# A change to a kernel

A Trainium2 kernel in raw Bass. Each change is traced through the code before it is run; then its result is given, and at the end why.

## The inputs

The reference program's inputs, by name, type and shape:

~~~text
x: float32 [3125, 256]
src: int32 [100000]
dst: int32 [100000]
edge_weight: float32 [100000]
L0_gnn_wq: float32 [256, 256]
L0_gnn_bq: float32 [256]
L0_gnn_wk: float32 [256, 256]
L0_gnn_bk: float32 [256]
L0_gnn_wv: float32 [256, 256]
L0_gnn_bv: float32 [256]
L0_gnn_ws: float32 [256, 256]
L0_gnn_bs: float32 [256]
L0_gnn_we: float32 [1, 1]
L0_gnn_be: float32 [1]
L0_gnn_g1: float32 [256]
L0_gnn_b1: float32 [256]
L0_gnn_g2: float32 [256]
L0_gnn_b2: float32 [256]
L0_gnn_w_ff1: float32 [256, 512]
L0_gnn_b_ff1: float32 [512]
L0_gnn_w_ff2: float32 [512, 256]
L0_gnn_b_ff2: float32 [256]
L0_ffn_router_w: float32 [32, 256]
L0_ffn_router_b: float32 [32]
L0_ffn_W1: float32 [32, 256, 64]
L0_ffn_b1: float32 [32, 64]
L0_ffn_W2: float32 [32, 64, 256]
L0_ffn_b2: float32 [32, 256]
~~~

## The kernel

This version passes the check below. Parts that the changes do not touch are left out, as marked.

~~~python
import concourse.bass as bass
from concourse import mybir
from contextlib import ExitStack
F32 = mybir.dt.float32
F32R = mybir.dt.float32r
BF16 = mybir.dt.bfloat16
I32 = mybir.dt.int32
U32 = mybir.dt.uint32
ALU = mybir.AluOpType
ACT = mybir.ActivationFunctionType
AX = mybir.AxisListType.X
N, D, E = 3125, 256, 100000
# ... lines 13 to 17 left out
P = 128
TILE = 125
NT = N // TILE
KH = D // P
CHUNK = 128
SUB = 2
PC = 8
PP = 98
EROW = PC * CHUNK
# ... lines 27 to 39 left out
SLOTS = NG * GROUP
SBLK = SLOTS // P
LO = 128
ROW = NT * LO
DIST = 5
TABW = 2 * CHUNK + 3 * CHUNK // 2
BIG = 1e30
# ... lines 47 to 51 left out
MJ = MB // 2
# ... lines 53 to 58 left out
SCH = [(c, min(512, ROW - c)) for c in range(0, ROW, 512)]
TRG = [(g, min(4, NT - g)) for g in range(0, NT, 4)]
class Order:
    def __init__(self, eng, sem, per=None):
        self.eng, self.sem, self.per, self.base, self.n = eng, sem, per, 0, 0
    def begin(self, t):
        self.base, self.n = t * self.per, 0
    def end(self):
        assert self.n == self.per, (self.n, self.per)
    def __call__(self, ins, mark=None):
        ins.then_inc(self.sem, 1)
        self.n += 1
        self.eng.wait_ge(self.sem, self.base + self.n)
        if mark is not None:
            self.eng.sem_inc(mark, 1)
def gnn_moe(nc, x, src, dst, edge_weight, wq, bq, wk, bk, wv, bv, ws, bs, we, be, g1, b1, g2, b2,
            w_ff1, b_ff1, w_ff2, b_ff2, router_w, router_b, W1, eb1, W2, eb2, out):
    ctx = ExitStack()
    with ctx:
        def sb(name, shape, dt=F32):
            return ctx.enter_context(nc.sbuf_tensor(name, shape, dt))
        def sem(name):
            return ctx.enter_context(nc.semaphore(name))
        def sem2(name):
            return [sem(name + "0"), sem(name + "1")]
        edge_tab = nc.dram_tensor("edge_tab", [NC, TABW], F32)
        term_rows = nc.dram_tensor("term_rows", [3, SLOTS * SUB, CHUNK], BF16)
        dist_dram = nc.dram_tensor("dist_dram", [DIST, LO], BF16)
# ... lines 87 to 93 stand in the diff
        step_col = sb("step_col", [P, SBLK])
        win_col = sb("win_col", [P, NW // TILE])
# ... lines 96 to 98 left out
        before = sb("before", [P, P])
        node_id = sb("node_id", [P, NT])
        wq_sb = sb("wq_sb", [P, KH, D])
        wk_sb = sb("wk_sb", [P, KH, D])
# ... lines 103 to 116 left out
        row = {k: v[0] for k, v in rows.items()}
        with nc.sbuf_tensor("kT", [P, KH, NT, LO], F32) as kT, nc.sbuf_tensor("tables", [P, KH * ROW], F32) as tables:
            pass
# ... lines 120 to 129 stand in the diff
            at[0] += cols
            assert at[0] <= ARENA, at[0]
            return arena[0:rows_, at[0] - cols:at[0]]
        step_space = at[0]
        w_e, neg_e = view(EROW, PP), view(EROW + 1, PP)
# ... lines 135 to 151 left out
        diag_c, diag_e = s_diag.rearrange("p (b e) -> p b e", b=PS), e_diag.rearrange("p (b e) -> p b e", b=4)
        c_row = view(SLOTS)
# ... lines 154 to 160 stand in the diff
        STAGES = 4
# ... lines 162 to 178 stand in the diff
            for d in shape:
                n *= d
            v = view(n)
# ... lines 182 to 184 left out
        gT, x1T, xfT = two(FF // P, TILE), two(KH, TILE), two(KH, TILE)
        x1c, xf = two(D), two(D)
# ... lines 187 to 194 stand in the diff
        ES, AHEAD, FILL = 8, 5, 6
        EVEN = TILE // 16 * 16
        w1s = V_buf[:, 0:2 * ES * KH * HID].rearrange("p (s c) -> p s c", s=2 * ES)
        w2s = V_buf[:, 2 * ES * KH * HID:2 * ES * (KH * HID + W2_ROW)].rearrange("p (s c) -> p s c", s=2 * ES)
# ... lines 199 to 204 left out
        from_row, to_row = view(MJ).bitcast(U32), view(MJ).bitcast(U32)
# ... lines 206 to 210 left out
        cidx = sb("cidx", [P, SUB, SBLK], U32)
# ... lines 212 to 219 left out
        st1 = wv_sb[0:TILE, 0, 0:6 * NT].rearrange("p (t c) -> p t c", c=6)
        small_at = [0]
        def small(cols):
            small_at[0] += cols
            return wk_sb[0:TILE, 0, small_at[0] - cols:small_at[0]]
        st2, st3 = (small(2 * 6).rearrange("p (s c) -> p s c", s=2) for _ in range(2))
        mv2, mv3 = (small(2 * 2).rearrange("p (s c) -> p s c", s=2) for _ in range(2))
        minus_half = sb("minus_half", [TILE, 1])
        rs2, rs3 = small(2), small(2)
        mean, rstd = sb("mean", [TILE, NT]), sb("rstd", [TILE, NT])
# ... lines 230 to 235 stand in the diff
        XLOADS = 5
        (pads_set, dst_in, edges_in, scal_in, kv_params_in, params_in, pool_ord, consts_set, dist_in, ws_set,
         ones_set) = (sem(n) for n in (
            "pads_set", "dst_in", "edges_in", "scal_in", "kv_params_in", "params_in", "pool_ord", "consts_set",
            "dist_in", "ws_set", "ones_set"))
        dve_mark, pool_mark = sem("dve_mark"), sem("pool_mark")
        dve_ord, diag_set, rows_bc, dist_set = sem("dve_ord"), sem("diag_set"), sem("rows_bc"), sem("dist_set")
        guard_set, val_set, tab_stored = sem("guard_set"), sem("val_set"), sem("tab_stored")
# ... lines 244 to 250 stand in the diff
        excluded, xb_set = sem("excluded"), sem("xb_set")
        h_ready, hT_ps, hT_ready, kq_ps, vs_ps, k_ready, q_ready, vs_ready = (sem(n) for n in (
            "h_ready", "hT_ps", "hT_ready", "kq_ps", "vs_ps", "k_ready", "q_ready", "vs_ready"))
        q_stored = sem2("q_stored")
        rows_in = sem2("rows_in")
        dist_done, x_ready, y_ready, prod_done, sum_ord, sums_ready = (sem(n) for n in (
            "dist_done", "x_ready", "y_ready", "prod_done", "sum_ord", "sums_ready"))
        stored = [sem(f"stored{q}") for q in range(STAGES)]
        q_in, a_in = sem2("q_in"), sem2("a_in")
        k_hi_set, k_split, q_hi_set, q_split = (sem(n) for n in ("k_hi_set", "k_split", "q_hi_set", "q_split"))
        (gidx_set, s_ready, s_used, nmax_set, e_ready, p_ready, front_ord, tr_ready, pt_ready, attn_done, o_used, back_ord,
         x1_ready) = (sem(n) for n in (
            "gidx_set", "s_ready", "s_used", "nmax_set", "e_ready", "p_ready", "front_ord", "tr_ready", "pt_ready",
            "attn_done", "o_used", "back_ord", "x1_ready"))
        (x1s_set, x1n_set, x1b_set, x2s_set, x2_set) = (sem(n) for n in ("x1s_set", "x1n_set", "x1b_set", "x2s_set", "x2_set"))
        st2_set, mv2_set, rs2_set, st3_set, mv3_set, rs3_set = (sem(n) for n in (
            "st2_set", "mv2_set", "rs2_set", "st3_set", "mv3_set", "rs3_set"))
        (x1c_set, x1T_ps, x1T_set, f1_ps, g_set, f2_ps, y2_used, xf_set, xfc_set, xfT_ps, xfT_set, lg_ps,
         lg_set) = (sem(n) for n in (
            "x1c_set", "x1T_ps", "x1T_set", "f1_ps", "g_set", "f2_ps", "y2_used", "xf_set", "xfc_set", "xfT_ps", "xfT_set",
            "lg_ps", "lg_set"))
        (w_made, hot_set, ranks_ps, own_set, placed, ids_ps, rows_set, rows_stored, ones_row, xsT_ps, xsT_set,
# ... lines 273 to 292 stand in the diff
                front(2 * i + 1, 1, i)
                back(2 * i, 0, i)
                front(2 * i + 2, 0, i + 1)
                back(2 * i + 1, 1, i)
# ... lines 297 to 309 left out
        def pipeline(eng, *stages, n=NT, per=2):
            most = max(lag for _, lag in stages)
            begin = -(-(most + per + 1) // per)
            end = n // per
            def at_time(i, r):
                for step, lag in stages:
                    c = r - lag
                    if not (isinstance(i, int) and not 0 <= per * i + c < n):
                        step(per * i + c, c % per, i + c // per)
            for t in range(per * begin):
                at_time(t // per, t % per)
            with eng.Fori(begin, end) as i:
                for r in range(per):
                    at_time(i, r)
            for t in range(per * end, n + most):
                at_time(t // per, t % per)
# ... lines 326 to 352 left out
        def wait_from(eng, s, value):
            if not (isinstance(value, int) and value <= 0):
                eng.wait_ge(s, value)
# ... lines 356 to 375 left out
        def _(sp):
            for i in range(XLOADS):
                c = slice(i * NT // XLOADS, (i + 1) * NT // XLOADS)
                for rows_ in (slice(0, EVEN), slice(EVEN, TILE)):
                    sp.dma_start(V[rows_, c, :], x_t[rows_, c, :]).then_inc(nodes_in[i], 16)
            sp.wait_ge(pads_set, 3)
            whole = E // EROW
            cut = whole // 16 * 16
            for ap, dram, s in ((di, dst, dst_in), (w_e, edge_weight, edges_in), (si, src, edges_in)):
                v = dram[0:whole * EROW].rearrange("(p j) -> p j", j=EROW)
                sp.dma_start(ap[0:cut, 0:EROW], v[0:cut, :]).then_inc(s, 16)
                sp.dma_start(ap[cut:whole, 0:EROW], v[cut:whole, :]).then_inc(s, 16)
                sp.dma_start(ap[whole:whole + 1, 0:E - whole * EROW], dram[whole * EROW:E].unsqueeze(0)).then_inc(s, 16)
# ... lines 389 to 395 left out
            sp.wait_ge(code_set, 1)
            sp.wait_ge(val_set, 1)
# ... lines 398 to 404 stand in the diff
                                 ).then_inc(terms_stored, 16)
            def load_rows(n, s):
                sp.dma_start(dist_rows[2:DIST, s, :], term_rows.ap().rearrange("c i e -> c (i e)")[
                    :, bass.ds(n * LOADW, LOADW)]).then_inc(rows_in[s], 16)
            sp.wait_ge(terms_stored, 16 * SUB * SBLK)
            load_rows(0, 0)
            load_rows(1, 1)
# ... lines 412 to 422 stand in the diff
                    load_rows(2 * i + j // LOADG + 2, j // LOADG)
                sp.wait_ge(sums_ready, g + 1)
                sp.dma_start(adj_v[:, bass.ds(g * GROUP, GROUP), :],
                             stage[0:TILE, j % STAGES, :, :]).then_inc(stored[j % STAGES], 16)
            turns(sp, put)
            for t in range(2, 4):
# ... lines 429 to 439 stand in the diff
                    sp.dma_start(x_all[rows_, c, :], x_t[rows_, c, :]).then_inc(nodes_in[i], 16)
            def put_rows(t, s, u):
                sp.wait_ge(xf_set, t + 1)
                sp.dma_start(rows_t[:, bass.ds(t, 1), 0:D].rearrange("p t d -> p (t d)"), node_tile(xf_all, t)).then_inc(rows_stored, 16)
                sp.dma_start(rows_t[:, bass.ds(t, 1), D:2 * D].rearrange("p t d -> p (t d)"), node_tile(x1, t)).then_inc(rows_stored, 16)
# ... lines 445 to 447 left out
            for j in range(MJ):
                s = j % ES
                if j >= ES:
                    sp.wait_ge(o_ps, j - ES + 1)
                expert = sp.value_load(own_i[2 * j:2 * j + 1, 0:1], min_val=0, max_val=NEXP - 1)
                sp.dma_start(w1s[:, 2 * s, :], w1_v[:, bass.ds(expert, 1), :].rearrange("p e c -> p (e c)")
                             ).then_inc(w_in[s], 16)
                sp.dma_start(w2s[0:XROW, 2 * s, :], w2_v[:, bass.ds(expert, 1), :].rearrange("r e c -> r (e c)")
                             ).then_inc(w_in[s], 16)
            for s in range(ES):
                sp.wait_ge(out_done[s], 16 * (MJ // ES))
        @block.gpsimd
        def _(pool):
            nc.gpsimd.memset(ident[:, :], 0.0).then_inc(pool_ord, 1)
            nc.gpsimd.memset(before[:, :], 1.0).then_inc(pool_ord, 1)
            nc.gpsimd.iota(node_id[:, :], [[TILE, NT]], base=1, channel_multiplier=1,
                           allow_small_or_imprecise_dtypes=True).then_inc(consts_set, 1)
            pool.wait_ge(pool_ord, 2)
            nc.gpsimd.affine_select(out=ident[:, :], in_=ident[:, :], compare_op=ALU.not_equal, fill=1.0, base=0,
                                    pattern=[[-1, P]], channel_multiplier=1).then_inc(consts_set, 1)
            nc.gpsimd.memset(ones[:, :], 1.0).then_inc(consts_set, 1)
            nc.gpsimd.iota(iota_c[:, :], [[1, PS], [PS, PP]], base=0, channel_multiplier=0,
                           allow_small_or_imprecise_dtypes=True).then_inc(consts_set, 1)
            nc.gpsimd.iota(iota_row[:, :], [[1, P]], base=0, channel_multiplier=0,
                           allow_small_or_imprecise_dtypes=True).then_inc(consts_set, 1)
            nc.gpsimd.iota(step_col[:, :], [[P, SBLK]], base=0, channel_multiplier=1,
                           allow_small_or_imprecise_dtypes=True).then_inc(consts_set, 1)
            nc.gpsimd.iota(win_col[:, :], [[TILE, NWB]], base=0, channel_multiplier=1,
# ... lines 476 to 481 stand in the diff
                d = ws_sb[:, k, k * P:(k + 1) * P]
                nc.gpsimd.tensor_tensor(d, d, ident[:, :], ALU.add).then_inc(ws_set, 1)
# ... lines 484 to 487 left out
            for b in range(SBLK):
# ... lines 489 to 495 stand in the diff
            pool.wait_ge(q_stored[0], 16 * (NT // 2 + 1))
            pool.wait_ge(q_stored[1], 16 * (NT // 2))
# ... lines 498 to 501 left out
            def fetch(t, s, u):
# ... lines 503 to 509 stand in the diff
                nc.gpsimd.indirect_dma_start(
                    A_sb[0:TILE, s, :], None, adj.ap()[0:early_rows if isinstance(t, int) and t < 2 else SLOTS * WIN, :],
                    bass.IndirectOffsetOnAxis(ap=gidx[0:TILE, s:s + 1], axis=0)).then_inc(a_in[s], 16)
            each(pool, fetch)
            def ffn_offset(t, s, u):
                pool.wait_ge(x1c_set, t + 1)
                pool.sem_inc(pool_mark, 1)
                nc.gpsimd.tensor_tensor(node_tile(x1, t), node_tile(x1, t), row["bf2"][0:TILE, :], ALU.add).then_inc(x1b_set, 1)
            def norm_offset(t, s, u):
# ... lines 519 to 521 left out
                nc.gpsimd.tensor_tensor(node_tile(x_all, t), node_tile(x_all, t), row["b2"][0:TILE, :], ALU.add).then_inc(xb_set, 1)
# ... lines 523 to 539 left out
            for j in range(-AHEAD, MJ):
                g = j + AHEAD
                if g < MJ:
# ... lines 543 to 549 stand in the diff
                                                 ys[:, j % ES, :], None, bounds_check=N - 1, oob_is_err=False
                                                 ).then_inc(out_done[j % ES], 16)
        @block.scalar
        def _(act):
# ... lines 554 to 558 left out
            act.wait_ge(consts_set, NCONST)
            nc.scalar.mul(bqs_col[:, :], bq_col[:, :], SCALE).then_inc(q_ready, 1)
            act.wait_ge(stats_set, 1)
            def n_norm(t, s, u):
                wait_from(act, hT_ps, t - 1)
                nc.scalar.activation(h[:, s, :], node_tile(V, t), ACT.Identity, bias=nmr[:, bass.ds(t, 1)],
                                     scale=rstd[:, bass.ds(t, 1)]).then_inc(h_ready, 1)
            def n_front(t, s, u):
                act.wait_ge(hT_ps, t + 1)
                wait_from(act, vs_ps, t - 1)
                nc.scalar.copy(hT[:, s, :, :], bank[2 + s][:, 0:KH * TILE].rearrange("p (k t) -> p k t", k=KH)).then_inc(hT_ready, 1)
            def n_back(t, s, u):
# ... lines 571 to 577 left out
                wait_from(act, q_stored[s], 16 * u)
                for m in range(KH):
                    ins = nc.scalar.activation(qs[:, s, m, :], bank[4 + s][:, (KH + m) * TILE:(KH + m + 1) * TILE], ACT.Identity,
                                               bias=bqs_col[:, m:m + 1], scale=SCALE)
# ... lines 582 to 591 stand in the diff
                step(2 * i + 1, 1, i, i + 1)
            act.wait_ge(stats_set, 2)
            with act.Fori(1, KV_FIRST) as i:
# ... lines 595 to 609 left out
            def query_parts(t, s, u):
                act.wait_ge(q_in[s], 16 * (u + 1))
                wait_from(act, s_ready, len(SCH) * (t - 1))
                nc.scalar.copy(q_hi[:, s, :, :], qT[:, s, :, :]).then_inc(q_hi_set, 1)
            act.wait_ge(terms_stored, 16 * SUB * SBLK)
            def columns(g, j, i):
# ... lines 616 to 618 left out
                for k in range(GC):
                    i = g * GC + k
                    ins = nc.scalar.activation(Ys[:, q, k, :], bank[2 + s][:, k * LO:(k + 1) * LO], ACT.Relu,
                                               scale=nval_tab[:, bass.ds(i, 1)])
                ins.then_inc(y_ready, 1)
            turns(act, columns)
# ... lines 625 to 632 stand in the diff
                nc.scalar.copy(k_hi[:, :, j, :], kT[:, :, j, :]).then_inc(k_hi_set, 1)
# ... lines 634 to 643 stand in the diff
                            act.wait_ge(nmax_set, t_next + 1)
                        exps(t_next, 1 - s, g - 1)
                if t_next is not None:
                    exps(t_next, 1 - s, len(SCH) - 1)
            assert len(TRG) == len(SCH)
            act.wait_ge(k_ready, NT)
            act.wait_ge(sums_ready, NG)
            for t in range(2):
# ... lines 652 to 657 stand in the diff
            for t in range(2):
                weights(t, t, t + 1, 0)
            with act.Fori(1, NT // 2 - 1) as i:
# ... lines 661 to 665 left out
            def f_pick(t, s, u):
                act.wait_ge(x1n_set, t + 1)
                wait_from(act, x1T_ps, t - 1)
                nc.scalar.copy(x1c[0:TILE, s, :], node_tile(x1, t)).then_inc(x1c_set, 1)
            def f_copy(t, s, u):
                act.wait_ge(x1T_ps, t + 1)
                wait_from(act, f1_ps, t - 1)
                nc.scalar.copy(x1T[:, s, :, :], bank[s][:, 0:KH * TILE].rearrange("p (k t) -> p k t", k=KH)).then_inc(x1T_set, 1)
# ... lines 674 to 720 left out
        def _(dve):
# ... lines 722 to 748 left out
            def st_tile(st, t):
                return st[:, bass.ds(t, 1), :].rearrange("p t c -> p (t c)")
# ... lines 751 to 758 left out
            for part in ((0,), range(1, XLOADS)):
# ... lines 760 to 763 left out
                t0, t1 = part[0] * NT // XLOADS, (part[-1] + 1) * NT // XLOADS
# ... lines 765 to 847 left out
                od(V_.tensor_copy(c_row[:, c:c + n], bank[c // 512][:, 0:n]))
            od(V_.memset(keep_tab[:, 0:1], 0.0))
# ... lines 850 to 856 stand in the diff
            dve.wait_ge(tab_set, SBLK)
            dve.wait_ge(terms_stored, 16 * SUB * SBLK)
            def query_rest(t, s, u):
                dve.wait_ge(q_hi_set, t + 1)
                V_.tensor_tensor(q_lo[:, s, :, :], qT[:, s, :, :], q_hi[:, s, :, :].bitcast(F32), ALU.subtract).then_inc(q_split, 1)
# ... lines 862 to 871 left out
            def sums(g, j, i):
# ... lines 873 to 875 left out
                for k in range(GROUP):
# ... lines 877 to 885 left out
                    else:
                        ins = V_.scalar_tensor_tensor(stage[0:TILE, q, k, :], prev,
                                                      keep_tab[0:TILE, bass.ds(g * GROUP + k, 1)], ps, ALU.mult, ALU.add)
                    ins.then_inc(sum_ord if k < GROUP - 1 else sums_ready, 1)
                    if not (isinstance(i, int) and i == TURNS - 1 and j > BODY - STAGES):
# ... lines 891 to 897 stand in the diff
                j = slice(c // LO, (c + n) // LO)
                dve.wait_ge(k_hi_set, b + 1)
                V_.tensor_tensor(k_lo[:, :, j, :], kT[:, :, j, :], k_hi[:, :, j, :].bitcast(F32), ALU.subtract).then_inc(k_split, 1)
            def exclude(t, s, u):
                dve.wait_ge(a_in[s], 16 * (u + 1))
                wait_from(dve, tr_ready, len(TRG) * (t - 1))
                V_.tensor_scalar(Z[0:TILE, s, :], A_sb[0:TILE, s, :], 0.0, -BIG, ALU.is_equal, ALU.mult).then_inc(excluded, 1)
            def guard(t, s, u):
                f_ord.begin(t)
                dve.wait_ge(excluded, t + 1)
                for b, (c, n) in enumerate(SCH):
                    dve.wait_ge(s_ready, len(SCH) * t + b + 1)
                    dve.sem_inc(dve_mark, 1)
                    V_.tensor_tensor_reduce(out=Z[0:TILE, s, c:c + n], in0=bank[b % 4][0:TILE, 0:n], in1=Z[0:TILE, s, c:c + n],
                                            scale=1.0, scalar=-BIG, op0=ALU.add, op1=ALU.max,
                                            accum_out=mx[:, b:b + 1]).then_inc(s_used, 1)
                dve.wait_ge(s_used, len(SCH) * (t + 1))
# ... lines 915 to 937 stand in the diff
                query_rest(t, t, 0)
# ... lines 939 to 956 stand in the diff
                v = node_tile(x1, t)
                dve.wait_ge(x1s_set, t + 1)
                V_.scalar_tensor_tensor(v, v, rstd[:, bass.ds(t, 1)], row["b1"][0:TILE, :], ALU.mult, ALU.add).then_inc(x1n_set, 1)
            def y2_sum(t, s, u):
                dve.wait_ge(f2_ps, t + 1)
                dve.wait_ge(x1b_set, t + 1)
                V_.tensor_tensor(node_tile(x1, t), bank[4 + s][0:TILE, 0:D], node_tile(x1, t), ALU.add).then_inc(y2_used, 1)
            def y2_stats(t, s, u):
                dve.wait_ge(y2_used, t + 1)
                dve.sem_inc(dve_mark, 1)
                V_.bn_stats(st2[:, s, :], node_tile(x1, t)).then_inc(st2_set, 1)
            def y2_var(t, s, u):
                dve.wait_ge(st2_set, t + 1)
                dve.sem_inc(dve_mark, 1)
                V_.bn_aggr(mv2[:, s, :], st2[:, s, :]).then_inc(mv2_set, 1)
            def x2_scale(t, s, u):
                v = node_tile(x1, t)
                dve.wait_ge(rs2_set, 2 * t + 2)
                V_.scalar_tensor_tensor(v, v, mv2[:, s, 0:1], row["g2"][0:TILE, :], ALU.subtract, ALU.mult).then_inc(x2s_set, 1)
# ... lines 976 to 1075 left out
        def _(pe):
            mm = nc.tensor.matmul
# ... lines 1078 to 1163 left out
            def front(t, s, u):
                pe.wait_ge(q_split, t + 1)
                for b, (c, n) in enumerate(SCH):
                    ahead = len(SCH) - 4
                    wait_from(pe, s_used, len(SCH) * t + (b - 3 if b >= 4 else min(b + 1 - ahead, 0)))
                    if isinstance(t, int) and t == 0:
                        pe.wait_ge(k_split, b + 1)
                    j = slice(c // LO, (c + n) // LO)
                    parts = [(q, v, k) for k in range(KH) for q, v in ((q_hi, k_hi), (q_hi, k_lo), (q_lo, k_hi))]
                    for i, (q, v, k) in enumerate(parts):
                        ins = mm(bank[b % 4][0:TILE, 0:n], q[:, s, k, :], v[:, k, j, :].rearrange("p j l -> p (j l)"),
                                 start=(i == 0), stop=(i == len(parts) - 1))
# ... lines 1176 to 1190 stand in the diff
                    ins.then_inc(tr_ready, 1)
                    if g:
                        weigh(g - 1)
# ... lines 1194 to 1200 stand in the diff
                pe.wait_ge(x1c_set, t + 1)
                wait_from(pe, x1T_set, t - 1)
# ... lines 1203 to 1217 left out
            def r_tr(t, s, u):
# ... lines 1219 to 1221 left out
                transposed(xf[0:TILE, s, :] if picked else node_tile(xf_all, t), bank[6 + s]).then_inc(xfT_ps, 1)
# ... lines 1223 to 1237 left out
            for i in range(XLOADS):
                pe.wait_ge(placed, i + 1)
                for t in range(i * NT // XLOADS, (i + 1) * NT // XLOADS):
                    ins = mm(bank[4][:, 0:2 * MJ], in_slot[:, t, :], in_tile[:, t, :], start=(t == 0), stop=(t == NT - 1))
# ... lines 1242 to 1248 stand in the diff
                ins.then_inc(xsT_ps, 1)
            def e_1(j, s, u):
                pe.wait_ge(xsT_set, j + 1)
                pe.wait_ge(w_in[s], 64 * (u + 1))
# ... lines 1253 to 1288 left out
~~~

## The check

Each version is built for the chip and then run in the instruction-level simulator with its race detector on. The run must end, and the outputs must be finite and agree with the reference within bounds. A version can fail by a data race, a semaphore race, a deadlock, NaN or inf, wrong values, a read of memory that it has not written, or a refusal by the build. The simulator fills memory that was never written with NaN and refuses most reads of bytes that still belong to an earlier tile.

## Change 1, to the kernel above

~~~diff
--- before.py
+++ after.py
@@ -87,7 +87,8 @@
         adj = nc.dram_tensor("adj", [SLOTS * WIN, ROW], F32)
         rows_dram = nc.dram_tensor("rows_dram", [N, 2 * D], F32)
         w_dram = nc.dram_tensor("w_dram", [NEXP, XROW, W2_ROW], F32)
-        q_dram = nc.dram_tensor("q_dram", [NT, P, KH * TILE], F32)
+        q_dram = nc.dram_tensor("q_dram", [NT, P, KH * TILE + D], F32)
+        y_dram = nc.dram_tensor("y_dram", [N, D], F32)
         ident = sb("ident", [P, P])
         ones = sb("ones", [P, P])
         iota_row = sb("iota_row", [P, P])
@@ -120,10 +121,14 @@
         k_lo = sb("k_lo", [P, KH, NT, LO], F32R)
         k_hi = sb("k_hi", [P, KH, NT, LO], F32R)
         q_hi, q_lo = sb("q_hi", [P, 2, KH, TILE], F32R), sb("q_lo", [P, 2, KH, TILE], F32R)
-        V_buf = sb("V", [P, NT * D])
+        with nc.sbuf_tensor("V", [P, NT * D], F32) as V_buf, nc.sbuf_tensor("late", [P, NT * D], F32) as late:
+            pass
+        v_parts = sb("v_parts", [P, 2, NT * D], F32R)
         V = V_buf[0:TILE, :].rearrange("p (t d) -> p t d", d=D)
-        x1 = sb("x1", [TILE, NT, D])
+        x1 = kT[:, :, :, :].rearrange("p k j l -> p (k j l)")[0:TILE, :].rearrange("p (t d) -> p t d", d=D)
         ARENA = 19050
+        with (nc.sbuf_tensor("p_hi", [P, 2, 4, TILE], F32R) as p_hi, nc.sbuf_tensor("p_lo", [P, 2, 4, TILE], F32R) as p_lo):
+            pass
         arena = sb("arena", [P, ARENA])
         at = [0]
         def view(cols, rows_=P):
@@ -154,7 +159,10 @@
         code_tab, nval_tab = (tables[:, i * SLOTS * SUB:(i + 1) * SLOTS * SUB] for i in range(2))
         keep_tab = tables[:, 2 * SLOTS * SUB:2 * SLOTS * SUB + SLOTS]
         h = view(2 * D, TILE).rearrange("p (s d) -> p s d", s=2)
-        hT, qs = (view(2 * KH * TILE).rearrange("p (s k t) -> p s k t", s=2, k=KH) for _ in range(2))
+        hT = view(2 * KH * TILE).rearrange("p (s k t) -> p s k t", s=2, k=KH)
+        out_rows = view(2 * (KH * TILE + D)).rearrange("p (s c) -> p s c", s=2)
+        qs = out_rows[:, :, 0:KH * TILE].rearrange("p s (k t) -> p s k t", k=KH)
+        skip_out = out_rows[:, :, KH * TILE:KH * TILE + D]
         win_of = view(TILE, TILE)
         pick = view(WIN * TILE, TILE).rearrange("p (q m) -> p q m", q=WIN)
         at[0] = step_space
@@ -162,17 +170,19 @@
         Xs = view(STAGES * GC * TILE).rearrange("p (s k m) -> p s k m", s=STAGES, k=GC)
         Ys = view(STAGES * GC * LO).rearrange("p (s k l) -> p s k l", s=STAGES, k=GC)
         stage = view(STAGES * GROUP * LO).rearrange("p (s k l) -> p s k l", s=STAGES, k=GROUP)
+        sums_end = at[0]
         assert at[0] <= SBLK * SUB * TABW
         at[0] = SBLK * SUB * TABW
         LOADW = LOADG * GC * CHUNK
         dist_rows = view(LOADW)[0:DIST, :].bitcast(BF16).rearrange("p (s c) -> p s c", s=2)
         assert at[0] <= edges_end
         step_end = at[0]
-        at[0] = 0
-        PT = view(2 * NT * TILE).rearrange("p (s j d) -> p s j d", s=2, j=NT)
+        assert 2 * 2 * 4 * TILE <= sums_end
+        at[0] = sums_end
         Z = view(2 * ROW).rearrange("p (s c) -> p s c", s=2)
+        assert at[0] >= step_end
         A_sb = view(2 * ROW).rearrange("p (s c) -> p s c", s=2)
-        assert at[0] - 2 * ROW >= step_end
+        skip_in, y_out = (view(2 * D, TILE).rearrange("p (s c) -> p s c", s=2) for _ in range(2))
         at[0] = 0
         def two(*shape):
             n = 2
@@ -187,8 +197,7 @@
         x_all = tables[0:TILE, 0:NT * D].rearrange("p (t d) -> p t d", d=D)
         xf_all = x_all
         RT = NT * NEXP
-        k_flat = kT[:, :, :, :].rearrange("p k j l -> p (k j l)")
-        lg, work, hot32, total, upto, fresh = (k_flat[:, i * RT:(i + 1) * RT] for i in range(6))
+        lg, work, hot32, total, upto, fresh = (late[:, i * RT:(i + 1) * RT] for i in range(6))
         hot = hot32.bitcast(BF16)[:, 0:RT]
         by_tile = lambda ap: ap.rearrange("p (t e) -> p t e", e=NEXP)
         by_exp = lambda ap: ap.rearrange("p (e t) -> p e t", t=NT)
@@ -230,6 +239,7 @@
         var, dif = sb("var", [TILE, NT]), sb("dif", [TILE, NT])
         nmr = tables[0:TILE, KH * ROW - 7 * NT:KH * ROW - 6 * NT]
         mx, mxr, nmax, den, rden = (small(n) for n in (8, 1, 2, 2, 2))
+        den_parts = small(2 * len(SCH)).rearrange("p (s c) -> p s c", s=2)
         has = small(2)
         yt = ws_sb[0:TILE, 0, :]
         bank = [ctx.enter_context(nc.psum_tensor(f"bank{i}", [P, 512], F32)) for i in range(8)]
@@ -244,7 +254,7 @@
         terms_stored = sem("terms_stored")
         code_set, idx_set, rel_set, tabT_done, tab_set, keep_set = (sem(n) for n in (
             "code_set", "idx_set", "rel_set", "tabT_done", "tab_set", "keep_set"))
-        gath_in = [sem(f"gath_in{b}") for b in range(SBLK)]
+        slot_in = [sem(f"slot_in{b}") for b in range(SBLK)]
         last_set, spread_ps, arow_set = (sem(n) for n in ("last_set", "spread_ps", "arow_set"))
         stats_set = sem("stats_set")
         nodes_in = [sem(f"nodes_in{i}") for i in range(XLOADS)]
@@ -273,20 +283,28 @@
          hid_ps, hid_set, o_ps, ys_set) = (sem(n) for n in (
             "w_made", "hot_set", "ranks_ps", "own_set", "placed", "ids_ps", "rows_set", "rows_stored", "ones_row",
             "xsT_ps", "xsT_set", "hid_ps", "hid_set", "o_ps", "ys_set"))
-        xs_in, w_in, out_done = ([sem(f"{n}{q}") for q in range(ES)] for n in ("xs_in", "w_in", "out_done"))
+        w_in, out_done = ([sem(f"{n}{q}") for q in range(ES)] for n in ("w_in", "out_done"))
+        skip_got, y_stored = sem2("skip_got"), sem2("y_stored")
+        y_got = [sem(f"y_got{i}") for i in range(3)]
+        p_split = sem("p_split")
+        EDGE_ROWS = 16 * SUB
         NWB = NW // TILE
-        NCONST = 9
+        NCONST = 10
         x_t = x.rearrange("(t p) d -> p t d", p=TILE)
         rows_t = rows_dram.ap().rearrange("(t p) c -> p t c", p=TILE)
         w1_v = W1.rearrange("e (p k) h -> p e (k h)", k=KH)
         w2_v = w_dram.ap().rearrange("e r c -> r e c")
         adj_v = adj.ap().rearrange("(s d) (h l) -> (d h) s l", d=WIN, l=LO)
         q_v = q_dram.ap().rearrange("t p c -> p t c")
+        y_v = y_dram.ap().rearrange("(t p) d -> p t d", p=TILE)
         edge_tab_v = edge_tab.ap().rearrange("(p k) c -> p k c", k=PC)
         def node_tile(v, t):
             return v[:, bass.ds(t, 1), :].rearrange("p t d -> p (t d)")
         R_LAG = 7
         KV_FIRST = 7
+        Y_PARTS = ((0, 5), (5, 14), (14, NT - 2))
+        V_PARTS = [slice(i * NT // 5 * D, (i + 1) * NT // 5 * D) for i in range(5)]
+        assert SBLK == ES
         SPREAD_AT, ROWS_AT, COUNTS_AT = 4, 10, 11
         def skewed(eng, front, back, pause=None):
             def pair(i):
@@ -398,7 +416,7 @@
             for rows_ in (slice(0, cut), slice(cut, PP)):
                 sp.dma_start(edge_tab_v[rows_, :, :], tab_e[rows_, :, :]).then_inc(tab_stored, 16)
             for b in range(SBLK):
-                sp.wait_ge(gath_in[b], 16 * SUB)
+                sp.wait_ge(slot_in[b], 16 * SUB)
                 for u in range(SUB):
                     sp.dma_start(term_rows.ap().rearrange("c (i u) e -> i c u e", u=SUB)[b * P:(b + 1) * P, :, u, :],
                                  gath[:, b, u, 2 * CHUNK:TABW].bitcast(BF16).rearrange("p (c e) -> p c e", c=3)
@@ -412,11 +430,19 @@
             def load_q(t, s, u):
                 wait_from(sp, q_split, t - 1)
                 sp.dma_start(qT[:, s, :, :].rearrange("p k t -> p (k t)"),
-                             q_v[:, bass.ds(t, 1), :].rearrange("p t c -> p (t c)")).then_inc(q_in[s], 16)
+                             q_v[:, bass.ds(t, 1), 0:KH * TILE].rearrange("p t c -> p (t c)")).then_inc(q_in[s], 16)
+            def load_skip(t):
+                if t >= 2:
+                    sp.wait_ge(o_used, t - 1)
+                sp.dma_start(skip_in[:, t % 2, :], q_v[0:TILE, t, KH * TILE:KH * TILE + D]).then_inc(skip_got[t % 2], 16)
+            def store_y(t):
+                sp.wait_ge(x1_ready, t + 1)
+                sp.dma_start(y_v[:, t, :], y_out[:, t % 2, :]).then_inc(y_stored[t % 2], 16)
             sp.wait_ge(q_stored[0], 16 * (NT // 2 + 1))
             sp.wait_ge(q_stored[1], 16 * (NT // 2))
             for t in range(2):
                 load_q(t, t, 0)
+                load_skip(t)
             def put(g, j, i):
                 if j % LOADG == LOADG - 2 and not (isinstance(i, int) and i == TURNS - 1):
                     sp.wait_ge(dist_done, g + 2)
@@ -429,11 +455,18 @@
                 load_q(t, t % 2, t // 2)
                 for dst_ap, src_ap in w_parts[2 * (t - 2):2 * (t - 1)]:
                     sp.dma_start(dst_ap, src_ap, allow_slow_non_contiguous=True).then_inc(w_made, 16)
-            with sp.Fori(2, NT // 2) as i:
-                load_q(2 * i, 0, i)
-                load_q(2 * i + 1, 1, i)
-            load_q(NT - 1, 0, NT // 2)
+            load_q(4, 0, 2)
+            for t in range(NT - 2):
+                load_skip(t + 2)
+                store_y(t)
+                if t + 5 < NT:
+                    load_q(t + 5, (t + 5) % 2, (t + 5) // 2)
             sp.wait_ge(s_ready, len(SCH) * NT)
+            for i, (t0, t1) in enumerate(Y_PARTS):
+                for s in range(2):
+                    sp.wait_ge(y_stored[s], 16 * ((t1 + 1 - s) // 2))
+                for rows_ in (slice(0, EVEN), slice(EVEN, TILE)):
+                    sp.dma_start(x1[rows_, t0:t1, :], y_v[rows_, t0:t1, :]).then_inc(y_got[i], 16)
             for i in range(XLOADS):
                 c = slice(i * NT // XLOADS, (i + 1) * NT // XLOADS)
                 for rows_ in (slice(0, EVEN), slice(EVEN, TILE)):
@@ -476,6 +509,8 @@
                            allow_small_or_imprecise_dtypes=True).then_inc(consts_set, 1)
             nc.gpsimd.memset(kT[:, :, :, TILE:LO], 0.0).then_inc(consts_set, 1)
             nc.gpsimd.memset(minus_half[:, :], -0.5).then_inc(consts_set, 1)
+            pool.wait_ge(consts_set, NCONST - 1)
+            nc.gpsimd.memset(skip_out[TILE // 32 * 32:P, :, :], 0.0).then_inc(consts_set, 1)
             pool.wait_ge(kv_params_in, 16 * len(first_params))
             pool.wait_ge(consts_set, NCONST)
             for k in range(KH):
@@ -489,7 +524,7 @@
                 for u in range(SUB):
                     nc.gpsimd.indirect_dma_start(
                         gath[:, b, u, :], None, edge_tab.ap()[:, :],
-                        bass.IndirectOffsetOnAxis(ap=cidx[:, u, b:b + 1], axis=0)).then_inc(gath_in[b], 16)
+                        bass.IndirectOffsetOnAxis(ap=cidx[:, u, b:b + 1], axis=0)).then_inc(slot_in[b], 16)
             nc.gpsimd.memset(dist_rows[0:2, :, :], 1.0).then_inc(ones_set, 1)
             pool.wait_ge(arow_set, 1)
             pool.wait_ge(keep_set, 1)
@@ -503,7 +538,7 @@
                 if isinstance(t, int) and t == 2:
                     for q in range(STAGES):
                         pool.wait_ge(stored[q], 16 * (NG // STAGES))
-                wait_from(pool, p_ready, t - 1)
+                wait_from(pool, p_ready, len(SCH) * (t - 1))
                 nc.gpsimd.tensor_copy(gidx[0:TILE, s:s + 1], arow[0:TILE, bass.ds(t, 1)]).then_inc(gidx_set, 1)
                 pool.wait_ge(gidx_set, t + 1)
                 pool.sem_inc(pool_mark, 1)
@@ -543,7 +578,7 @@
                     if g >= ES:
                         pool.wait_ge(ys_set, g - ES + 1)
                     nc.gpsimd.indirect_dma_start(xs[:, g % ES, :], None, rows_dram.ap()[:, :],
-                                                 bass.IndirectOffsetOnAxis(ap=from_row[:, g:g + 1], axis=0)).then_inc(xs_in[g % ES], 16)
+                                                 bass.IndirectOffsetOnAxis(ap=from_row[:, g:g + 1], axis=0)).then_inc(slot_in[g % ES], 16)
                 if j >= 0:
                     pool.wait_ge(ys_set, j + 1)
                     nc.gpsimd.indirect_dma_start(out[:, :], bass.IndirectOffsetOnAxis(ap=to_row[:, j:j + 1], axis=0),
@@ -582,10 +617,10 @@
                 ins.then_inc(q_ready, 1)
                 act.wait_ge(vs_ps, t + 1)
                 nc.scalar.copy(node_tile(V, t), bank[6 + s][0:TILE, 0:D])
-                nc.scalar.copy(node_tile(x1, t), bank[6 + s][0:TILE, D:2 * D]).then_inc(vs_ready, 1)
+                nc.scalar.copy(skip_out[0:TILE, s, :], bank[6 + s][0:TILE, D:2 * D]).then_inc(vs_ready, 1)
                 act.wait_ge(q_ready, t + 2)
-                act.dma_start(q_v[:, bass.ds(t, 1), :].rearrange("p t c -> p (t c)"),
-                              qs[:, s, :, :].rearrange("p k t -> p (k t)")).then_inc(q_stored[s], 16)
+                act.wait_ge(vs_ready, t + 1)
+                act.dma_start(q_v[:, bass.ds(t, 1), :].rearrange("p t c -> p (t c)"), out_rows[:, s, :]).then_inc(q_stored[s], 16)
             step = staged(n_norm, n_front, n_back)
             def turn_of_nodes(i):
                 step(2 * i, 0, i, i)
@@ -625,8 +660,7 @@
             def exps(t, s, b):
                 c, n = SCH[b]
                 ins = nc.scalar.activation(Z[0:TILE, s, c:c + n], Z[0:TILE, s, c:c + n], ACT.Exp, bias=nmax[:, s:s + 1])
-                if b == len(SCH) - 1:
-                    ins.then_inc(e_ready, 1)
+                ins.then_inc(e_ready, 1)
             def key_parts(b):
                 c, n = SCH[b]
                 j = slice(c // LO, (c + n) // LO)
@@ -634,10 +668,9 @@
             def weights(t, s, t_next, u):
                 if not (isinstance(t, int) and t + 2 >= NT):
                     query_parts(t + 2, s, u + 1)
-                wait_from(act, attn_done, t - 1)
                 for g, (j, n) in enumerate(TRG):
                     act.wait_ge(tr_ready, len(TRG) * t + g + 1)
-                    nc.scalar.copy(PT[0:TILE, s, j:j + n, :], bank[4 + g % 2][0:TILE, 0:n * TILE].rearrange(
+                    nc.scalar.copy(p_hi[0:TILE, (s + g) % 2, 0:n, :], bank[4 + g % 2][0:TILE, 0:n * TILE].rearrange(
                         "p (n d) -> p n d", n=n)).then_inc(pt_ready, 1)
                     if t_next is not None and g:
                         if g == 1:
@@ -652,6 +685,9 @@
                 query_parts(t, t, 0)
             for b in range(len(SCH)):
                 key_parts(b)
+            act.wait_ge(vs_ready, NT)
+            for c in V_PARTS:
+                nc.scalar.copy(v_parts[0:TILE, 1, c], V_buf[0:TILE, c]).then_inc(k_hi_set, 1)
             act.wait_ge(nmax_set, 1)
             for b in range(len(SCH)):
                 exps(0, 0, b)
@@ -850,7 +886,7 @@
             V_.tensor_tensor(keep_tab[:, 1:SLOTS], c_row[:, 1:SLOTS], c_row[:, 0:SLOTS - 1],
                              ALU.subtract).then_inc(keep_set, 1)
             for b in range(SBLK):
-                dve.wait_ge(gath_in[b], 16 * SUB)
+                dve.wait_ge(slot_in[b], 16 * SUB)
                 codes = gath[:, b, :, 0:CHUNK]
                 V_.tensor_scalar_add(codes, codes, wneg[:, b:b + 1]).then_inc(rel_set, 1)
             dve.wait_ge(keep_set, 1)
@@ -891,7 +927,7 @@
                         one_hot(g + STAGES - 1, (q - 1) % STAGES, k)
             turns(dve, sums)
             f_ord = Order(dve, front_ord, 1)
-            b_ord = Order(dve, back_ord, 6)
+            b_ord = Order(dve, back_ord, 8)
             dve.wait_ge(params_in, 16 * len(params))
             def key_rest(b):
                 c, n = SCH[b]
@@ -915,23 +951,61 @@
                 f_ord(V_.tensor_reduce(mxr[:, :], mx[:, 0:len(SCH)], AX, ALU.max))
                 V_.tensor_scalar(nmax[:, s:s + 1], mxr[:, :], -1.0, SHIFT, ALU.mult, ALU.add).then_inc(nmax_set, 1)
                 f_ord.end()
-            def weigh(t, s, u):
-                dve.wait_ge(e_ready, t + 1)
-                V_.tensor_tensor_reduce(out=Z[0:TILE, s, :], in0=Z[0:TILE, s, :], in1=A_sb[0:TILE, s, :], scale=1.0,
-                                        scalar=0.0, op0=ALU.mult, op1=ALU.add, accum_out=den[:, s:s + 1]).then_inc(p_ready, 1)
+            def weigh(t, s, b):
+                c, n = SCH[b]
+                dve.wait_ge(e_ready, len(SCH) * t + b + 1)
+                V_.tensor_tensor_reduce(out=Z[0:TILE, s, c:c + n], in0=Z[0:TILE, s, c:c + n], in1=A_sb[0:TILE, s, c:c + n],
+                                        scale=1.0, scalar=0.0, op0=ALU.mult, op1=ALU.add,
+                                        accum_out=den_parts[:, s, b:b + 1]).then_inc(p_ready, 1)
+            def weight_rest(t, s, g):
+                j, n = TRG[g]
+                dve.wait_ge(pt_ready, len(TRG) * t + g + 1)
+                slot = (s + g) % 2
+                V_.tensor_tensor(p_lo[0:TILE, slot, 0:n, :], bank[4 + g % 2][0:TILE, 0:n * TILE].rearrange(
+                    "p (n d) -> p n d", n=n), p_hi[0:TILE, slot, 0:n, :].bitcast(F32), ALU.subtract).then_inc(p_split, 1)
+            def value_rest(i):
+                c = V_PARTS[i]
+                dve.wait_ge(k_hi_set, len(SCH) + i + 1)
+                V_.tensor_tensor(v_parts[0:TILE, 0, c], V_buf[0:TILE, c], v_parts[0:TILE, 1, c].bitcast(F32),
+                                 ALU.subtract).then_inc(k_split, 1)
+            def mix(t, s, u):
+                LAG = 2
+                for g in range(len(TRG)):
+                    weight_rest(t, s, g)
+                    if g >= LAG and not (isinstance(t, int) and t + 1 >= NT):
+                        weigh(t + 1, 1 - s, g - LAG)
+                    if g == LAG and not (isinstance(t, int) and t + 2 >= NT):
+                        query_rest(t + 2, s, u + 1)
+                if not (isinstance(t, int) and t + 1 >= NT):
+                    for b in range(len(SCH) - LAG, len(SCH)):
+                        weigh(t + 1, 1 - s, b)
+            def first_weigh(t, s, u):
+                if isinstance(t, int) and t == 0:
+                    for i in range(len(V_PARTS)):
+                        value_rest(i)
+                    for b in range(len(SCH)):
+                        weigh(0, 0, b)
             def back(t, s, u):
+                late_tile = isinstance(t, int) and t >= NT - 2
                 b_ord.begin(t)
-                dve.wait_ge(p_ready, t + 1)
+                dve.wait_ge(p_ready, len(SCH) * (t + 1))
+                b_ord(V_.tensor_reduce(den[:, s:s + 1], den_parts[:, s, :], AX, ALU.add))
                 b_ord(V_.tensor_scalar(has[:, s:s + 1], den[:, s:s + 1], 0.0, None, ALU.is_gt))
                 b_ord(V_.tensor_scalar_max(rden[:, s:s + 1], den[:, s:s + 1], 1e-37))
                 b_ord(V_.reciprocal(rden[:, s:s + 1], rden[:, s:s + 1]))
                 dve.wait_ge(attn_done, t + 1)
-                V_.scalar_tensor_tensor(yt[:, :], bank[6 + s][0:TILE, 0:D], rden[:, s:s + 1], node_tile(x1, t),
+                dve.wait_ge(skip_got[s], 16 * (u + 1))
+                b_ord(V_.scalar_tensor_tensor(yt[:, :], bank[6 + s][0:TILE, 0:D], rden[:, s:s + 1], skip_in[:, s, :],
+                                              ALU.mult, ALU.add))
+                V_.scalar_tensor_tensor(yt[:, :], bank[6 + s][0:TILE, D:2 * D], rden[:, s:s + 1], yt[:, :],
                                         ALU.mult, ALU.add).then_inc(o_used, 1)
                 dve.wait_ge(o_used, t + 1)
                 b_ord(V_.scalar_tensor_tensor(yt[:, :], row["bv"][0:TILE, :], has[:, s:s + 1], yt[:, :], ALU.mult, ALU.add))
-                b_ord(V_.tensor_tensor(node_tile(x1, t), yt[:, :], row["bs"][0:TILE, :], ALU.add), dve_mark)
-                b_ord(V_.bn_stats(st_tile(st1, t), node_tile(x1, t)))
+                if not late_tile:
+                    wait_from(dve, y_stored[s], 16 * u)
+                y = node_tile(x1, t) if late_tile else y_out[:, s, :]
+                b_ord(V_.tensor_tensor(y, yt[:, :], row["bs"][0:TILE, :], ALU.add), dve_mark)
+                b_ord(V_.bn_stats(st_tile(st1, t), y))
                 dve.sem_inc(x1_ready, 1)
                 b_ord.end()
             for t in range(2):
@@ -939,18 +1013,18 @@
             for b in range(len(SCH)):
                 key_rest(b)
             def early_statistics(t, s, u):
-                if isinstance(t, int) and t == NT - 1:
+                if isinstance(t, int) and t == NT - 3:
                     statistics(st1, 0, NT - 2)
-            def later_query_rest(t, s, u):
-                if not (isinstance(t, int) and t < 2):
-                    query_rest(t, s, u)
-            pipeline(dve, (guard, 1), (back, 3), (early_statistics, 2), (later_query_rest, 0), (weigh, 1), (exclude, 0))
+            pipeline(dve, (guard, 1), (first_weigh, 1), (mix, 2), (exclude, 0), (back, 2), (early_statistics, 2))
             od(V_.memset(hid[HID:XROW, :, :], 1.0))
             dve.sem_inc(ones_row, 1)
             def x1_scale(t, s, u):
                 v = node_tile(x1, t)
                 if isinstance(t, int) and t == 3:
                     statistics(st1, NT - 2, NT)
+                for i, (t0, t1) in enumerate(Y_PARTS):
+                    if isinstance(t, int) and t == min(t0, 13):
+                        dve.wait_ge(y_got[i], 32)
                 V_.scalar_tensor_tensor(v, v, mean[:, bass.ds(t, 1)], row["g1"][0:TILE, :], ALU.subtract, ALU.mult).then_inc(
                     x1s_set, 1)
             def x1_offset(t, s, u):
@@ -1176,15 +1250,22 @@
                     ins.then_inc(s_ready, 1)
             def back(t, s, u):
                 wait_from(pe, o_used, t - 1)
-                pe.wait_ge(p_ready, t + 1)
                 def weigh(g):
                     j0, n = TRG[g]
-                    pe.wait_ge(pt_ready, len(TRG) * t + g + 1)
+                    pe.wait_ge(p_split, len(TRG) * t + g + 1)
+                    slot = (s + g) % 2
                     for j in range(j0, j0 + n):
-                        ins = mm(bank[6 + s][0:TILE, 0:D], PT[0:TILE, s, j, :], V[:, j, :], start=(j == 0), stop=(j == NT - 1))
+                        c = slice(j * D, (j + 1) * D)
+                        whole = (bank[6 + s][0:TILE, 0:2 * D], p_hi[0:TILE, slot, j - j0, :], v_parts[0:TILE, :, c])
+                        rest = (bank[6 + s][0:TILE, D:2 * D], p_lo[0:TILE, slot, j - j0, :], v_parts[0:TILE, 1, c])
+                        for o, w, v in ((whole, rest) if j == 0 else (rest, whole)):
+                            ins = mm(o, w, v, start=(j == 0 and o is whole[0]), stop=(j == NT - 1 and o is whole[0]))
                     return ins
+                if isinstance(t, int) and t == 0:
+                    pe.wait_ge(k_split, len(SCH) + len(V_PARTS))
                 for g, (j0, n) in enumerate(TRG):
-                    wait_from(pe, pt_ready, len(TRG) * t + (g - 1 if g >= 2 else 0))
+                    pe.wait_ge(p_ready, len(SCH) * t + g + 1)
+                    wait_from(pe, p_split, len(TRG) * t + (g - 1 if g >= 2 else 0))
                     for j in range(n):
                         ins = tr(bank[4 + g % 2][0:TILE, j * TILE:(j + 1) * TILE],
                                  Z[0:TILE, s, (j0 + j) * LO:(j0 + j) * LO + TILE], ident[0:TILE, 0:TILE])
@@ -1194,7 +1275,7 @@
                 weigh(len(TRG) - 1).then_inc(attn_done, 1)
             skewed(pe, front, back)
             pe.wait_ge(s_used, len(SCH) * NT)
-            pe.wait_ge(pt_ready, len(TRG) * NT)
+            pe.wait_ge(p_split, len(TRG) * NT)
             pe.wait_ge(o_used, NT)
             pe.wait_ge(params_in, 16 * len(params))
             def f_tr(t, s, u):
@@ -1242,7 +1323,7 @@
             ins.then_inc(ids_ps, 1)
             pe.wait_ge(rows_set, 1)
             def e_tr(j, s, u):
-                pe.wait_ge(xs_in[s], 16 * (u + 1))
+                pe.wait_ge(slot_in[s], EDGE_ROWS + 16 * (u + 1))
                 wait_from(pe, xsT_set, j - 1)
                 for k in range(KH):
                     ins = tr(bank[j_bank(0, s)][:, k * P:(k + 1) * P], xs[:, s, k:D:KH], ident[:, :])
~~~

### Trace

1. Hunks, in order.
   - DRAM: `q_dram` rows grow to 506 floats; `y_dram` is new.
   - SBUF: `V`/`late` sit under `v_parts`; `x1` becomes a view of `kT`; `p_hi`/`p_lo` sit under the arena start; `out_rows` holds `qs` and `skip_out`.
   - Arena: `PT` goes, `Z` starts at `sums_end`, `skip_in`/`y_out` are added; `lg`... move to `late`; `den_parts` is added.
   - Semaphores: `gath_in`/`xs_in` merge into `slot_in`; `skip_got`, `y_stored`, `y_got`, `p_split` are new; NCONST is 10.
   - SP: `load_skip`, `store_y`, `y_got` loads. Pool: `skip_out` memset, `p_ready` in sevens. Act: `skip_out` copy, `e_ready` per chunk, `p_hi`, V copies.
   - DVE: `weigh` per chunk, `weight_rest`, `value_rest`, `mix`, a longer `back`. PE: hi/lo products in banks 6 and 7.

2. Constants. Visible increments of `consts_set`: node_id, ident, ones, iota_c, iota_row, step_col, win_col, kT, minus_half = 9, and the memset makes 10. Pool waits for `NCONST - 1` = 9, so no self-wait arises. The memset starts at partition 96 and overlaps act's rows 96 to 124, but act has `act.wait_ge(consts_set, NCONST)` first. Rows 125 to 127 of the stored row are therefore written.

3. Q and skip store. Is `skip_out[s]` overwritten while its DMA reads? `wait_from(act, q_stored[s], 16 * u)` stands before both copies. The DMA now waits `vs_ready` t+1 as well as `q_ready` t+2, so both halves have landed.

4. `slot_in`. Each gets 32 from the edge gathers and then 16 per xs gather. The early waits are 32; PE waits 32 + 16(u+1). The terms are stored before any xs gather, hence 32 cannot be met by a later kind. `SBLK == ES` is asserted, giving 8 slots. Semaphore count: 8 removed, 2+2+3+1 = 8 added.

5. Space. `late` adds 25600 bytes and the old `x1` frees 25600. WIN*25 = 125 is implied by `adj_v`; GC and GROUP are left out, but the arena is guarded by `assert at[0] <= ARENA`. The fixed part after `sums_end` is 6400+6400+1024 = 13824 columns, leaving 5226 for `sums_end`. With GC = 4 and GROUP = 2 it would be 2000+2048+1024 = 5072, which fits. `A_sb` still begins past `step_end` by the new assert. `den_parts` takes 14 of the 256 columns in `wk_sb`.

6. `kT` shares bytes with `k_lo`. Can `x1` damage it? DVE writes x1 tiles 23 and 24 directly, columns 5888 to 6399, which is k=1, j=21 to 24. Round 25 of the pipeline runs guard(24) before back(23), and guard(24) waits for `s_ready` 175. Every read of `k_lo` is then finished. SP's reload of tiles 0 to 22 has `sp.wait_ge(s_ready, len(SCH) * NT)`.

7. V split. Act waits `vs_ready` 25, then writes the high part into `late`; DVE subtracts in place over V after `k_hi_set` 7+i+1. PE waits `k_split` 12 = 7+5 at t=0. Act issues these copies before exps(0), and guard(0) does not depend on them: no cycle.

8. `p_hi` slots. The global group is n = 7t+g and the slot is (t+g)%2, the same parity as n, so slots alternate across tiles (t=0,g=6: slot 0; t=1,g=0: slot 1). Act rewrites the slot of n-2 after `tr_ready` n+1. PE issued weigh(n-2) before that transpose, and the Trainium skill's TensorE page says matmuls complete in program order. `p_lo` follows through `pt_ready`. The first `p_hi` write comes after act's `sums_ready` NG, so Xs underneath is free.

9. Banks 4 and 5. DVE reads after act's copy (`pt_ready`), and PE overwrites only after `p_split` 7t+g-1, or 7t for g below 2. Act's next copy is in the other bank. No two engines share a bank.

10. Banks 6 and 7. `whole` writes 512 fp32 columns, one full bank. At j=0 it goes first with start, covering both halves; `rest` then adds to D:2D. For later j neither starts, and at j=24 `whole` comes last with stop. Columns 0:D hold hi·lo, D:2D hold hi·hi + lo·hi; DVE adds both times rden. The moving operand is [125,2,256] against an output [125,512]: equal element counts, non-contiguous only between the halves. Whether the builder demands equal ranks is not shown.

11. DVE order. `mix(t)` runs after guard(t+1), so `nmax` t+2 exists when act waits in g=1. Weigh(t+1,b) waits e_ready 7(t+1)+b+1; act issues exps b after copy b+1, while DVE has passed weight_rest b+2. Query_rest(t+2) needs `q_hi_set`, issued at the start of weights(t). Last trips: mix(22) handles query 24, mix(23) only weighs 24, mix(24) neither. `exclude(t)` needs tr_ready 7(t-1): exclude(2) follows mix(0), so PE can finish those transposes.

12. `b_ord`: reduce, is_gt, max, reciprocal, skip sum, bv, bs, bn_stats = 8, matching the constant. The second PSUM sum is closed by `o_used`.

13. SP order: does it starve DVE? Iteration t loads skip t+2 after o_used t+1, stores y(t) after x1_ready t+1, and loads q(t+5) after q_split t+4, made in mix(t+1). Mix(t+1) needs q(t+3), loaded at iteration t-2 (q(4) before the loop). Back(t+1) needs skip t+1, loaded at iteration t-1; back(t+2) needs y_stored from store(t). No cycle; the loop ends at t=22.

14. `y_stored` waits: (0,5) gives 3 and 2 stores, (5,14) gives 7 and 7, (14,23) gives 12 and 11, all correct. Could the 48 be filled by mixed DMAs? Back(t) waits for store(t-2) before x1_ready, so one store per parity is outstanding at most. `y_got` needs 32 from two DMAs, the full count.

15. x1_scale waits at int t 0, 5 and 13. With lag 0 and begin = 7 the static rounds are 0 to 13, covering all three; that pipeline call is left out. Early statistics at t=22 follows back(22) in the same round.

16. `skip_in` is filled after both `q_stored` totals but without `arow_set`. Whether `pick` or `win_of` lies under it is in left-out lines. Likewise the place of `hid` against `y_out`, whose last stores may still be in flight at that memset. Neither can be pursued.

17. Pool fetch(t) waits `p_ready` 7(t-1), so weigh(t-2) has finished with `A_sb[s]`.

18. Weighing: no printed line fails. The riskiest new access is x1 over `k_lo`, closed by guard(24)'s s_ready wait and SP's s_ready total. What remains is an unseen arena overlap or an operand shape check. The forecast is a pass.

Verdict before the run: it passes the check (chance of passing: 75 in 100).

### Result

The version passed the check. It also gave the right result on a Trainium2 chip.

## Why change 1 passed

A near version failed with a data race:

~~~text
RaceCondition: Single-core race (core 0)
READ(wk_sb) without proper synchronization with prior op WRITE(wk_sb) which is DVE instruction #2356, but this READ is only synchronized with DVE instructions through #2355.
Prior Instruction I-6153 : DVE TENSOR_TENSOR_REDUCE wait:S[e_ready]>=17 out=[dt.float32@arena_set+6096:[[19050, 125], [1, 512]], dt.float32@wk_sb_set+53:[[512, 125], [1, 1]]] in=[dt.float32@arena_set+6096:[[19050, 125], [1, 512]], dt.float32@arena_set+12496:[[19050, 125], [1, 512]], 0, 1] isa_opcode=174 verify=True op_name=TENSOR_TENSOR_REDUCE rd1_en=True subdim=0 shape=CustomDveShape.TTSS imm2=0.0 row=2 perf_max=0 stateful=False 
[cut]
~~~

From that version to this one:

~~~diff
--- before.py
+++ after.py
@@ -303,5 +303,5 @@
         R_LAG = 7
         KV_FIRST = 7
-        Y_PARTS = ((0, 5), (5, 14), (14, NT - 3))
+        Y_PARTS = ((0, 5), (5, 14), (14, NT - 2))
         V_PARTS = [slice(i * NT // 5 * D, (i + 1) * NT // 5 * D) for i in range(5)]
         assert SBLK == ES
@@ -457,10 +457,9 @@
                     sp.dma_start(dst_ap, src_ap, allow_slow_non_contiguous=True).then_inc(w_made, 16)
             load_q(4, 0, 2)
-            for t in range(NT - 3):
+            for t in range(NT - 2):
                 load_skip(t + 2)
                 store_y(t)
                 if t + 5 < NT:
                     load_q(t + 5, (t + 5) % 2, (t + 5) // 2)
-            load_skip(NT - 1)
             sp.wait_ge(s_ready, len(SCH) * NT)
             for i, (t0, t1) in enumerate(Y_PARTS):
@@ -988,5 +987,5 @@
                         weigh(0, 0, b)
             def back(t, s, u):
-                late_tile = isinstance(t, int) and t >= NT - 3
+                late_tile = isinstance(t, int) and t >= NT - 2
                 b_ord.begin(t)
                 dve.wait_ge(p_ready, len(SCH) * (t + 1))
@@ -1015,7 +1014,7 @@
                 key_rest(b)
             def early_statistics(t, s, u):
-                if isinstance(t, int) and t == NT - 1:
+                if isinstance(t, int) and t == NT - 3:
                     statistics(st1, 0, NT - 2)
-            pipeline(dve, (guard, 1), (first_weigh, 1), (mix, 2), (exclude, 0), (back, 3), (early_statistics, 2))
+            pipeline(dve, (guard, 1), (first_weigh, 1), (mix, 2), (exclude, 0), (back, 2), (early_statistics, 2))
             od(V_.memset(hid[HID:XROW, :, :], 1.0))
             dve.sem_inc(ones_row, 1)
~~~

The easiest place to break is `den_parts`, which has two parities. In round r, `mix(r-2)` runs `weigh(r-1)` and writes parity (r-1)%2. With `(back, 2)`, `back(r-2)` then reduces the other parity, and `p_ready` at `len(SCH) * (t + 1)` completes its seven parts. The next writer of that parity, `mix(r-1)`, comes a round later, after `b_ord` has waited on the reduce.

The near version had `(back, 3)`. Round 3 ran `mix(1)`, whose `weigh(2, 0, 2)` waits `e_ready` 7*2+2+1 = 17 and writes `wk_sb` column 51+2 = 53. These are the message's numbers. `back(0)` then reduced the same parity, waiting only for `p_ready` 7. The reader is cut from the message; it is likely this `tensor_reduce(den[:, s:s + 1], den_parts[:, s, :], ...)`. It would use tile 2's parts for tile 0, even on an ordered queue.

The old kernel also had `(back, 3)`, but `(weigh, 1)` stood after it in the tuple, so tile r-3 was read before tile r-1 overwrote it. The rule comes from the code and the message. Lag 2 also needs `late_tile` at NT-2: `back(22)` now runs in round 24, before `guard(24)` has waited `s_ready` 175.

The trace in hindsight. No step decided it: none tests reuse of `den_parts`, the spot where the near version broke. Step 11 gives the `mix` order and step 12 counts the reduce, but neither compares parities.

Step 9 is false in "Act's next copy is in the other bank": from g=6 to the next tile's g=0 both use bank 4. The transposes' wait for `p_split` 7(t+1) protects it.

Step 5 guessed GC = 4 and GROUP = 2; its sum of 5072 agrees with the message (6096 - 1024). Step 15's "begin = 7" rests on a left-out call. The pass settles for the checker the operand ranks of step 10 and the overlaps of step 16.

To carry over. When a pipeline stage is split or its lag changed, list for each two-slot buffer which tile the writer and the reader handle in one round, and in which order; different tiles of equal parity with the writer first mean overwritten data, even on one engine.
